# A change to a kernel

A Trainium2 kernel in Tile for eight cores. Each change is traced through the code before it is run; then its result is given, and at the end why.

## The inputs

From the reference program:

~~~python
kernel_name = 'mk_macaron_d1_jaxref_r4_e87e2b'
~~~

The reference program's inputs, by name, type and shape, before any split over the cores:

~~~text
L0_attn_x: bfloat16 [16, 512, 256]
L0_attn_Wq: bfloat16 [256, 1024]
L0_attn_bq: bfloat16 [1024]
L0_attn_Wkv: bfloat16 [256, 2048]
L0_attn_bkv: bfloat16 [2048]
L0_attn_Wo: bfloat16 [1024, 256]
L0_attn_bo: bfloat16 [256]
L0_ffn_slot_query: bfloat16 [1, 16, 256]
L0_ffn_d_Wq: bfloat16 [256, 256]
L0_ffn_d_Wk: bfloat16 [256, 256]
L0_ffn_d_Wv: bfloat16 [256, 256]
L0_ffn_d_Wo: bfloat16 [256, 256]
L0_ffn_d_bq: bfloat16 [256]
L0_ffn_d_bk: bfloat16 [256]
L0_ffn_d_bv: bfloat16 [256]
L0_ffn_d_bo: bfloat16 [256]
L0_ffn_c_Wq: bfloat16 [256, 256]
L0_ffn_c_Wk: bfloat16 [256, 256]
L0_ffn_c_Wv: bfloat16 [256, 256]
L0_ffn_c_Wo: bfloat16 [256, 256]
L0_ffn_c_bq: bfloat16 [256]
L0_ffn_c_bk: bfloat16 [256]
L0_ffn_c_bv: bfloat16 [256]
L0_ffn_c_bo: bfloat16 [256]
L0_ffn_e_ln_g: bfloat16 [16, 256]
L0_ffn_e_ln_b: bfloat16 [16, 256]
L0_ffn_e_W1: bfloat16 [16, 256, 1024]
L0_ffn_e_b1: bfloat16 [16, 1024]
L0_ffn_e_Wg: bfloat16 [16, 256, 1024]
L0_ffn_e_bg: bfloat16 [16, 1024]
L0_ffn_e_W2: bfloat16 [16, 1024, 256]
L0_ffn_e_b2: bfloat16 [16, 256]
~~~

## The kernel

This version passes the check below. Parts that the changes do not touch are left out, as marked.

~~~python
import contextlib
import numpy as np
import ml_dtypes
import concourse.bass as bass
from concourse import mybir
from concourse.replica_groups import get_cc_xor_peer_info
F32 = mybir.dt.float32
BF16 = mybir.dt.bfloat16
F16 = mybir.dt.float16
ACT = mybir.ActivationFunctionType
ALU = mybir.AluOpType
AX = mybir.AxisListType
GROUPS = [list(range(8))]
EXP_SET = "natural_log_exp_and_others"
ALL8 = ("core_a", "core_b", "hbm")
def input_shard_spec():
    spec = {"L0_attn_x": (ALL8, None, None)}
    for n, nd in (("ln_g", 2), ("ln_b", 2), ("W1", 3), ("b1", 2), ("Wg", 3), ("bg", 2), ("W2", 3), ("b2", 2)):
        spec["L0_ffn_e_" + n] = (ALL8,) + (None,) * (nd - 1)
    return spec
C_ID, C_NEG, C_BDM, C_SEL, C_FIRST = np.cumsum([0, 128, 128, 8, 16]).tolist()
C_BS, C_OBD, C_EX, C_CAUS, C_COS, C_SIN, C_END = np.cumsum([C_FIRST, 512, 128, 1024, 128, 512, 512]).tolist()
def _consts():
    p = np.arange(128)
    c = np.zeros((128, C_END), np.float32)
    c[:, C_ID:C_NEG] = np.eye(128)
    c[:, C_NEG:C_BDM] = -np.eye(128)
    c[:, C_BDM:C_SEL] = (p[:, None] // 16) == np.arange(8)[None, :]
    c[:, C_SEL:C_FIRST] = (p[:, None] % 16) == np.arange(16)[None, :]
    c[:, C_BS:C_OBD] = (p[:, None] == np.arange(512)[None, :] // 16) & (np.arange(512)[None, :] % 16 < 8)
    c[:, C_OBD:C_EX] = (p[:, None] // 16) == (p[None, :] // 16)
    c[:, C_CAUS:C_COS] = p[:, None] <= p[None, :]
    ang = (10000.0 ** (-2.0 * (p % 32) / 64.0))[:, None] * np.arange(512)[None, :]
    c[:, C_COS:C_SIN] = np.cos(ang)
    c[:, C_SIN:C_END] = np.where((p % 64) < 32, -1.0, 1.0)[:, None] * np.sin(ang)
    ex = c[:, C_EX:C_CAUS].reshape(128, 4, 2, 8, 16)
    for t in range(4):
        for i in range(2):
            for h in range(8):
                ex[t * 16 + 8 * i + h, t, i, h, :] = -1.0
    return c.astype(ml_dtypes.bfloat16)
class Bank:
    def __init__(self, tc):
        self.tc, self.first = tc, None
    def mm(self, out, lhsT, rhs, stop=False):
        nc = self.tc.nc
        i = nc.tensor.matmul(out, lhsT=lhsT, rhs=rhs, start=self.first is None, stop=stop, skip_group_check=True)
        if self.first is None:
            self.first = i
        else:
            self.tc.add_manual_dep(
                i.ins, self.first.ins.name,
                mybir.DependencyInfo(mybir.DependencyClass.NoSync, mybir.DependencyReason.DATA),
                reason="bank clear first",
            )
        return i
def kernel(tc, ins, outs):
    nc = tc.nc
    out = outs[0]
    I = {k[3:]: v.ap() if hasattr(v, "ap") and callable(v.ap) else v for k, v in ins.items()}
    zeros_d = nc.inline_tensor(np.zeros((128, 1024), ml_dtypes.bfloat16), name="zeros")
    consts_d = nc.inline_tensor(_consts(), name="consts")
    with tc.sbuf_pool(name="w", bufs=1) as W, tc.sbuf_pool(name="a", bufs=1) as A, \
            tc.sbuf_pool(name="tl", bufs=2) as TL, tc.sbuf_pool(name="t", bufs=1) as T, \
            tc.psum_pool(name="ps", bufs=2) as PS:
        def big():
            return PS.tile([128, 2, 512], F32, name="s", bufs=2)
        def otile():
            return PS.tile([128, 2, 512], F32, name="o", bufs=1)
        def gt(shape, dt=F32):
            return PS.tile(shape, dt, name="g", bufs=2)
        def bank():
            return Bank(tc)
        first = contextlib.ExitStack()
        HP = first.enter_context(tc.sbuf_pool(name="hp", bufs=1, reuse_waits="tile"))
        nc.scalar.preload_act_table_set(EXP_SET)
        x0 = [A.tile([128, 4, 256], BF16, name="x0_%d" % b) for b in range(2)]
        xd = I["attn_x"].rearrange("b (t p) d -> p b t d", p=128)
        cst = W.tile([128, C_END], BF16, name="cst")
        def load2(name, cols, eng, pool=W):
            t = pool.tile([128, 2, cols], BF16, name="w_" + name)
            eng.dma_start(out=t[:], in_=I[name].rearrange("(k p) n -> p k n", p=128))
            return t
        R_DQ, R_DV, R_DBO, R_N1 = 0, 2, 4, 6
        R_G, R_B, R_B2, R_CQ, R_CK, R_CV, R_BQ, R_BK, R_BV, R_N = (6 + np.cumsum([0, 4, 4, 4, 2, 2, 2, 8, 8, 8])).tolist()
        stg1 = A.tile([R_N1, 128], BF16, name="stg1")
        stg = A.tile([R_N - R_N1, 128], BF16, name="stg")
        cols = lambda nm: I[nm].rearrange("(r c) -> r c", c=128)
        ecols = lambda nm: I[nm].rearrange("e (r c) -> (e r) c", c=128)
        SY = nc.sync
        SY.dma_start(out=x0[0][:], in_=xd[:, 0])
        SY.dma_start(out=cst[:, 0:C_FIRST], in_=consts_d[:, 0:C_FIRST])
        dWk = load2("ffn_d_Wk", 256, SY, HP)
        slot = A.tile([16, 256], BF16, name="slot")
        SY.dma_start(out=slot[:], in_=I["ffn_slot_query"].rearrange("o s d -> (o s) d"))
        SY.dma_start(out=stg1[R_DQ:R_DQ + 2, :], in_=cols("ffn_d_bq"))
        dWq = load2("ffn_d_Wq", 256, SY, HP)
        SY.dma_start(out=stg1[R_DV:R_DV + 2, :], in_=cols("ffn_d_bv"))
        SY.dma_start(out=stg1[R_DBO:R_DBO + 2, :], in_=cols("ffn_d_bo"))
        SY.dma_start(out=x0[1][:], in_=xd[:, 1])
        dWv = load2("ffn_d_Wv", 256, SY)
        dWo = load2("ffn_d_Wo", 256, SY)
        for r0, n, src in ((R_G, 4, ecols("ffn_e_ln_g")), (R_B, 4, ecols("ffn_e_ln_b")), (R_B2, 4, ecols("ffn_e_b2")),
                           (R_CQ, 2, cols("ffn_c_bq")), (R_CK, 2, cols("ffn_c_bk")), (R_CV, 2, cols("ffn_c_bv")),
                           (R_BQ, 8, cols("attn_bq")), (R_BK, 16, cols("attn_bkv"))):
            SY.dma_start(out=stg[r0 - R_N1:r0 - R_N1 + n, :], in_=src)
        cWq = load2("ffn_c_Wq", 256, SY)
        eb = W.tile([32, 128], BF16, name="eb")
        SY.dma_start(out=eb[0:16, :], in_=ecols("ffn_e_b1"))
        SY.dma_start(out=eb[16:32, :], in_=ecols("ffn_e_bg"))
        SY.dma_start(out=cst[:, C_BS:C_OBD], in_=consts_d[:, C_BS:C_OBD])
        eW1 = W.tile([128, 2, 2, 1024], BF16, name="eW1")
        eWg = W.tile([128, 2, 2, 1024], BF16, name="eWg")
        eW2 = W.tile([128, 2, 8, 256], BF16, name="eW2")
        SY.dma_start(out=eW1[:], in_=I["ffn_e_W1"].rearrange("e (k p) f -> p e k f", p=128))
        SY.dma_start(out=eWg[:], in_=I["ffn_e_Wg"].rearrange("e (k p) f -> p e k f", p=128))
        cbo = A.tile([128, 256], BF16, name="cbo")
        SY.dma_start(out=cbo[:], in_=I["ffn_c_bo"].partition_broadcast(128))
        SY.dma_start(out=eW2[:], in_=I["ffn_e_W2"].rearrange("e (k p) f -> p e k f", p=128))
        cWk = load2("ffn_c_Wk", 256, SY)
        cWv = load2("ffn_c_Wv", 256, SY)
        cWo = load2("ffn_c_Wo", 256, SY)
        SY.dma_start(out=cst[:, C_OBD:], in_=consts_d[:, C_OBD:])
        wkv = I["attn_Wkv"].rearrange("(k p) n -> p k n", p=128)
        wqk = W.tile([128, 2, 2, 1024], BF16, name="wqk")
        SY.dma_start(out=wqk[:, 0], in_=I["attn_Wq"].rearrange("(k p) n -> p k n", p=128))
        SY.dma_start(out=wqk[:, 1], in_=wkv[:, :, 0:1024])
        aWv = W.tile([128, 2, 1024], BF16, name="aWv")
        SY.dma_start(out=aWv[:], in_=wkv[:, :, 1024:2048])
        aWo = W.tile([128, 8, 256], BF16, name="aWo")
        SY.dma_start(out=aWo[:], in_=I["attn_Wo"].rearrange("(k p) n -> p k n", p=128))
        abo = A.tile([1, 256], BF16, name="abo")
        SY.dma_start(out=abo[:], in_=I["attn_bo"].rearrange("(o d) -> o d", o=1))
        ident = cst[:, C_ID:C_NEG]
# ... lines 135 to 143 left out
        ident16 = W.tile([128, 128], F16, name="ident16")
        ident32 = W.tile([128, 128], F32, name="ident32")
        sel32 = W.tile([128, 16], F32, name="sel32")
# ... lines 147 to 149 left out
        epst = W.tile([128, 1], F32, name="epst")
        nc.vector.memset(epst[:], 1e-5)
        onet = W.tile([128, 1], F32, name="onet")
        nc.vector.memset(onet[:], 1.0)
        mean32 = W.tile([128, 128], F32, name="mean32")
        nc.vector.memset(mean32[:], 1.0 / 256.0)
        def split(pool, name, src, hp, eng=None, **kw):
            hi = pool.tile(list(src.shape), F16, name=name + "h", **kw)
            (eng or nc.vector.tensor_copy)(out=hi[:], in_=src)
            if not hp:
                return [hi]
            lo = pool.tile(list(src.shape), F16, name=name + "l", **kw)
            nc.vector.tensor_tensor(out=lo[:], in0=src, in1=hi[:], op=ALU.subtract)
            return [hi, lo]
        def terms(a, b):
            return [(x, y) for i, x in enumerate(a) for j, y in enumerate(b) if i + j < 2]
        def rstd_of(var_ap, n, name):
            ln = TL.tile([128, n], F32, name="ln" + name)
            p = var_ap.shape[0]
            nc.scalar.activation(out=ln[0:p], in_=var_ap, func=ACT.Ln, bias=epst[0:p, :])
            rs = TL.tile([128, n], F32, name="rs" + name)
            nc.scalar.activation(out=rs[0:p], in_=ln[0:p], func=ACT.Exp, scale=-0.5)
            return rs
        def layernorm_T(x, xnT, hp, pool=TL, ps=gt):
            dt = F32 if hp else xnT[0].dtype
            xn = pool.tile([128, 4, 256], dt, name="xn%d" % hp, bufs=1)
            def scale():
                st = TL.tile([128, 4, 6], F32, name="st")
                mv = TL.tile([128, 4, 2], F32, name="mv")
# ... lines 179 to 183 left out
                nb = TL.tile([128, 4], F32, name="nb")
# ... lines 185 to 209 left out
        def exchange(dst, src):
            with tc.collective(replica_groups=GROUPS, shared_outs=[dst[:]], sems=1) as cc:
                (recv,) = cc.sems
                inc = cc.remote_dma_broadcast_einops(dst[:], src[:], remote_sem=recv, rearrange="R p S f -> S p R f")
                cc.wait_inc(recv, inc, acquire=[dst[:]])
        B2 = range(2)
        def first_attention(x, b, xnT, hp, pool, VdL, S, ps=gt):
            np_ = 2 if hp else 1
            dAp = dA[:np_]
            mx = T.tile([128, 2], F16, name="mx", bufs=2)
            PT = [(T, pool)[n].tile([128, 4, 256], F16, name="PT%d" % n, bufs=2) for n in range(np_)]
            U = T.tile([128, 2, 128], F32, name="U", bufs=2)
            attn = S["attn"] = T.tile([128, 2, 16], F32 if hp else F16, name="attn%d" % hp, bufs=2)
            def peak():
                for i in range(2):
                    sp = ps([128, 512])
                    for k in range(2):
                        nc.tensor.matmul(sp[:], lhsT=dA[0][:, k, i * 128:(i + 1) * 128], rhs=xnT[0][:, k, :],
                                         start=k == 0, stop=k == 1)
                    nc.vector.tensor_reduce(out=mx[:, i:i + 1], in_=sp[:], axis=AX.X, op=ALU.max)
# ... lines 230 to 244 left out
            def weigh():
                sb_ = big()
                for t2 in range(2):
                    bk = bank()
                    for tt in range(2):
# ... lines 250 to 254 left out
                        for i in range(2):
                            bk.mm(o_[:, i * 128:(i + 1) * 128], mx[:, i:i + 1].broadcast_to([128, 128]), negI, stop=i == 1)
                    src = sb_[:, t2, :].rearrange("p (t c) -> p t c", t=2)
                    ts_ = slice(2 * t2, 2 * t2 + 2)
                    if hp:
                        P32 = pool.tile([128, 2, 256], F32, name="P32", bufs=2)
# ... lines 261 to 265 left out
            def mix():
                op = ps([128, 2, 129])
                rr = T.tile([128, 2], F32, name="rr", bufs=2)
# ... lines 269 to 277 left out
                for i in range(2):
                    nc.vector.scalar_tensor_tensor(
                        out=U[:, i, :].rearrange("p (h d) -> p h d", h=8),
                        in0=op[:, i, 0:128].rearrange("p (h d) -> p h d", h=8), scalar=rr[:, i:i + 1],
                        in1=bdm.unsqueeze(2).broadcast_to([128, 8, 16]), op0=ALU.mult, op1=ALU.mult)
            def gather_heads():
                ap_ = ps([128, 2, 16])
                for i in range(2):
                    nc.tensor.matmul(ap_[:, i, :], lhsT=U[:, i, :], rhs=sel32[:], start=True, stop=True)
                for i in range(2):
                    nc.vector.tensor_scalar(out=attn[:, i, :], in0=ap_[:, i, :], scalar1=bias[:, R_DV + i:R_DV + i + 1],
                                            scalar2=None, op0=ALU.add)
            return layernorm_T(x, xnT, hp, pool, ps) + [peak, values, weigh, mix, gather_heads]
        def send_slots(S, hp, ps=gt):
            np_ = 2 if hp else 1
            attnT = split(T, "attnT", S["attn"][:], True) if hp else [S["attn"]]
            ops = ps([128, 2, 16])
            bk = bank()
            for k in range(2):
                for i in range(2):
                    for n in range(np_):
                        bk.mm(ops[:, k, :], dWo[:, i, k * 128:(k + 1) * 128], attnT[n][:, i, :], stop=i == 1 and n == np_ - 1)
            o_s = T.tile([128, 8, 4], F32, name="o_s", bufs=2)
            nc.vector.tensor_tensor(out=o_s[:].rearrange("p r (k e) -> p k r e", k=2),
                                    in0=ops[:].rearrange("p k (r e) -> p k r e", e=2),
                                    in1=dcT[:].rearrange("p r k e -> p k r e"), op=ALU.add)
            S["o_r"] = A.tile([128, 8, 4], F32, name="o_r", bufs=2)
            exchange(S["o_r"], o_s)
        def experts(S, hp, ps=gt):
            np_ = 2 if hp else 1
            flat = lambda t: t[:].rearrange("p r k e -> p (r k e)")
            tl = {}
            def slot_norm():
                o_r = S["o_r"]
                orv = o_r[:].rearrange("p r (k e) -> p r k e", k=2)
                sq = T.tile([128, 8, 4], F32, name="sq")
# ... lines 314 to 320 left out
                m2 = T.tile([128, 16], F32, name="m2")
                var = T.tile([128, 16], F32, name="var")
                lnv = T.tile([128, 16], F32, name="lnv")
                rs = T.tile([128, 16], F32, name="rsx")
                cg = T.tile([128, 8, 4], F32, name="cg")
# ... lines 326 to 328 left out
                nc.scalar.activation(out=rs[:], in_=lnv[:], func=ACT.Exp, scale=-0.5)
                spread = lambda a: a.rearrange("p (r e) -> p r e", e=2).unsqueeze(2).broadcast_to([128, 8, 2, 2])
                cgv = cg[:].rearrange("p r (k e) -> p r k e", k=2)
                nc.vector.tensor_tensor(out=cgv, in0=orv, in1=spread(stp[:, 0, :]), op=ALU.subtract)
# ... lines 333 to 335 left out
                hT = tl["hT"] = T.tile([128, np_, 8, 2, 2], F16, name="hT%d" % hp)
                hp_ = [hT[:, n].rearrange("p r k e -> p (r k e)") for n in range(np_)]
                if hp:
                    h32 = T.tile([128, 8, 4], F32, name="h32")
# ... lines 340 to 345 left out
                obT = tl["obT"] = T.tile([128, 8, 4], F32, name="obT")
                nc.gpsimd.tensor_tensor(out=obT[:].rearrange("p r y -> p (r y)"), in0=o_r[:].rearrange("p r y -> p (r y)"),
                                        in1=flat(rep_["b2"]), op=ALU.add)
            def up():
                hT = tl["hT"]
                zp = tl["z"] = ps([128, 512 if hp else 256])
                zp = zp[:].rearrange("p (w e f n c) -> p w e f n c", w=2, e=2, f=8, n=np_)
                bk = bank()
                bk.mm(zp.rearrange("p w e f n c -> p (w e f) (n c)"), eb[:], bsel.rearrange("p (m c) -> p m c", c=16)[:, :, 0:8 * np_])
                for w, Wt in enumerate((eW1, eWg)):
                    for e in range(2):
                        for f in range(8):
                            for k in range(2):
                                bk.mm(zp[:, w, e, f], Wt[:, e, k, f * 128:(f + 1) * 128], hT[:, :, :, k, e], stop=k == 1)
            def silu():
                zp = tl["z"]
                if hp:
                    z = T.tile([128, 256], F32, name="z")
# ... lines 364 to 370 left out
                u = T.tile([128, 2, 128], F32, name="u")
# ... lines 372 to 376 left out
                ug = tl["ug"] = T.tile([128, np_, 2, 8, 8], F16, name="ug%d" % hp)
                gf = [ug[:, n].rearrange("p e f c -> p (e f c)") for n in range(np_)]
                if hp:
                    ug32 = T.tile([128, 128], F32, name="ug32")
# ... lines 381 to 385 left out
            def down():
# ... lines 387 to 393 left out
                y_s = T.tile([128, 8, 4], F32, name="y_s", bufs=2)
# ... lines 395 to 398 left out
                S["y_r"] = A.tile([128, 8, 4], F32, name="y_r", bufs=2)
                exchange(S["y_r"], y_s)
            return [slot_norm, up, silu, down]
        def project_q(xnT, hp, S):
            np_ = 2 if hp else 1
            qT = S["qT"] = [A.tile([128, 2, 512], F16, name="qT%d" % n, bufs=2) for n in range(np_)]
            qps = []
            def mm():
                qp2 = otile()
                for i in range(2):
                    qp = qp2[:, i, :]
                    qps.append(qp)
                    for k in range(2):
                        for n in range(np_):
                            nc.tensor.matmul(qp, lhsT=cWq[:, k, i * 128:(i + 1) * 128], rhs=xnT[n][:, k, :],
                                             start=k == 0 and n == 0, stop=k == 1 and n == np_ - 1)
            def add():
                for i, qp in enumerate(qps):
                    bq = bias[:, R_CQ + i:R_CQ + i + 1]
                    nc.scalar.activation(out=qT[0][:, i, :], in_=qp, func=ACT.Identity, bias=bq)
                    if hp:
                        nc.vector.scalar_tensor_tensor(out=qT[1][:, i, :], in0=qp, scalar=bq, in1=qT[0][:, i, :],
                                                       op0=ALU.add, op1=ALU.subtract)
            return mm, add
        def second_attention(S, b, x, x_out, hp):
            np_ = 2 if hp else 1
            tl = {}
            def keys_values():
                yv = S["y_r"][:].rearrange("p r (k e) -> p k r e", k=2)
                oT = [T.tile([128, 2, 16], F16, name="oT%d" % n) for n in range(np_)]
# ... lines 429 to 439 left out
                k32 = T.tile([128, 2, 16], F32 if hp else F16, name="k32_%d" % hp)
                v16 = T.tile([128, 2, 16], F16, name="v16")
# ... lines 442 to 446 left out
                def blocks(eng, nm, src):
                    t = T.tile([128, 2, 128], F16, name=nm)
                    eng.tensor_tensor(out=t[:].rearrange("p i (h s) -> p i h s", h=8),
                                      in0=src[:].unsqueeze(2).broadcast_to([128, 2, 8, 16]),
                                      in1=bdm.unsqueeze(1).unsqueeze(3).broadcast_to([128, 2, 8, 16]), op=ALU.mult)
                    return t
                tl["k"] = [blocks(nc.vector, "BDk%d" % n, kk[n]) for n in range(np_)]
                tl["v"] = blocks(nc.gpsimd, "BDv", v16)
            def row_max():
                s1 = big()
                s1v = s1[:].rearrange("p a (t c) -> p (a t) c", t=2)
                for t in range(4):
                    for i in range(2):
                        nc.tensor.matmul(s1v[:, t, i * 128:(i + 1) * 128],
                                         lhsT=S["qT"][0][:, i, t * 128:(t + 1) * 128], rhs=tl["k"][0][:, i, :],
                                         start=True, stop=True)
                    if t % 2 == 1:
                        a = t // 2
                        nc.vector.tensor_reduce(out=mx2[:, b, 32 * a:32 * a + 32],
                                                in_=s1[:, a].rearrange("p (n s) -> p n s", s=16), axis=AX.X, op=ALU.max)
            def max_T():
                mp = gt([128, 128], F16)
                nc.tensor.transpose(mp[:], mx2[:, b, :], ident16[:])
                mT = tl["mT"] = T.tile([128, 128], F16, name="mT")
                nc.vector.tensor_copy(out=mT[:], in_=mp[:])
                vop = gt([128, 2, 256])
                for i in range(2):
                    nc.tensor.matmul(vop[:, i, :], lhsT=tl["v"][:, i, :], rhs=cWo[:, i, :], start=True, stop=True)
                VO = tl["VO"] = T.tile([128, 2, 256], F16, name="VO")
                nc.vector.scalar_tensor_tensor(out=VO[:], in0=vop[:], scalar=0.5, in1=cbo[:].unsqueeze(1).broadcast_to([128, 2, 256]),
                                               op0=ALU.mult, op1=ALU.add)
            def probs():
                P = tl["P"] = T.tile([128, 2, 512], F16, name="PTc")
                s2 = big()
                for i in range(2):
                    bk = bank()
                    for bd_, q_ in terms(tl["k"], S["qT"]):
                        bk.mm(s2[:, i, :], bd_[:, i, :], q_[:, i, :])
                    for t in range(4):
                        bk.mm(s2[:, i, t * 128:(t + 1) * 128], expd[:, t, i, :], tl["mT"][:], stop=t == 3)
                    nc.scalar.activation(out=P[:, i, :], in_=s2[:, i, :], func=ACT.Exp)
            def normalise():
                P = tl["P"]
                lp = big()
                for i in range(2):
                    nc.tensor.matmul(lp[:, i, :], lhsT=onesBD, rhs=P[:, i, :], start=True, stop=True)
                    lnl = T.tile([128, 512], F32, name="lnl")
                    nc.scalar.activation(out=lnl[:], in_=lp[:, i, :], func=ACT.Ln)
                    rl = T.tile([128, 512], F16, name="rl", bufs=2)
                    nc.scalar.activation(out=rl[:], in_=lnl[:], func=ACT.Exp, scale=-1.0)
                    nc.vector.tensor_tensor(out=P[:, i], in0=P[:, i], in1=rl[:], op=ALU.mult)
            def finish():
                xp = big()
                for t2 in range(2):
                    bk = bank()
                    for i in range(2):
                        for tt in range(2):
                            t = 2 * t2 + tt
                            bk.mm(xp[:, t2, tt * 256:(tt + 1) * 256], tl["P"][:, i, t * 128:(t + 1) * 128], tl["VO"][:, i, :],
                                  stop=i == 1)
                    sl = slice(2 * t2, 2 * t2 + 2)
                    nc.vector.tensor_tensor(out=x_out[:, sl, :], in0=xp[:, t2, :].rearrange("p (t d) -> p t d", t=2),
                                            in1=x[:, sl, :], op=ALU.add)
            return [keys_values, row_max, max_T, probs, normalise, finish]
        def alt(shape, dt=F32):
            t = big()
            n = int(np.prod(shape[1:]))
            v = t[:].rearrange("p a c -> p (a c)")
            if dt != F32:
                v = v.bitcast(dt)
            v = v[:, 0:n]
            return v if len(shape) == 2 else v.rearrange("p (a c) -> p a c", a=shape[1])
        x1 = [A.tile([128, 4, 256], F32, name="x1_%d" % b) for b in B2]
# ... lines 520 to 523 left out
        slotT = HP.tile([128, 2, 16], BF16, name="slotT")
# ... lines 525 to 529 left out
        dWkT = HP.tile([128, 2, 256], BF16, name="dWkT")
        nc.vector.tensor_copy(out=dWkT[:], in_=wps[:])
        bias = W.tile([128, R_N], F32, name="bias")
# ... lines 533 to 540 left out
        qT16 = HP.tile([128, 2, 16], F32, name="qT16")
# ... lines 542 to 544 left out
        BDq = HP.tile([128, 2, 128], F32, name="BDq")
        for i in range(2):
            nc.vector.tensor_tensor(
                out=BDq[:, i, :].rearrange("p (h s) -> p h s", h=8),
                in0=qT16[:, i, :].unsqueeze(1).broadcast_to([128, 8, 16]),
                in1=bdm.unsqueeze(2).broadcast_to([128, 8, 16]), op=ALU.mult)
        BDq2 = split(HP, "BDq", BDq[:], True)
        aps = gt([128, 2, 256])
        bk = bank()
        for k in range(2):
            for i in range(2):
                for n, part in enumerate(BDq2):
                    bk.mm(aps[:, k, i * 128:(i + 1) * 128], dWkT[:, i, k * 128:(k + 1) * 128], part[:, i, :], stop=n == 1)
        dA = split(W, "dA", aps[:], True)
        Vd = [W.tile([128, 4, 2, 129], F16, name="Vd%d" % b) for b in B2]
        VdL = [HP.tile([128, 4, 2, 128], F16, name="VdL%d" % b) for b in B2]
        for b in B2:
            nc.gpsimd.memset(Vd[b][:, :, :, 128:129].rearrange("p t i o -> p (t i o)"), 1.0)
        dcT = W.tile([128, 8, 2, 2], F32, name="dcT")
        for k in range(2):
            nc.gpsimd.tensor_scalar(
                out=dcT[:, :, k], in0=slotT[:, k, :].rearrange("p (r e) -> p r e", e=2),
                scalar1=bias[:, R_DBO + k:R_DBO + k + 1], scalar2=None, op0=ALU.add)
        bps = gt([128, R_N - R_N1], BF16)
        nc.tensor.transpose(bps[:], stg[:], ident[0:R_N - R_N1, 0:R_N - R_N1])
        nc.vector.tensor_copy(out=bias[:, R_N1:R_N], in_=bps[:])
        rep_ = {}
        for nm, r0 in (("g", R_G), ("b", R_B), ("b2", R_B2)):
            rep_[nm] = W.tile([128, 8, 2, 2], F32, name="rep" + nm)
            for k in range(2):
                nc.gpsimd.tensor_copy(out=rep_[nm][:, :, k],
                                      in_=bias[:, r0 + k:r0 + 4:2].unsqueeze(1).broadcast_to([128, 8, 2]))
        mx2 = W.tile([128, 2, 128], F16, name="mx2")
        nc.gpsimd.memset(mx2[:], 0.0)
        nc.gpsimd.tensor_scalar(out=cbo[:], in0=cbo[:], scalar1=1.0 / 32.0, scalar2=None, op0=ALU.mult)
        xnT = [[A.tile([128, 2, 512], F16, name="xnT%d" % n, bufs=2) for n in range(2)] for b in B2]
        d0 = first_attention(x0[0], 0, xnT[0], True, HP, VdL[0], S1[0])
        d1 = first_attention(x0[1], 1, xnT[1], True, HP, VdL[1], S1[1], alt)
        e0, e1 = (experts(S1[b], True, ps) for b, ps in enumerate((gt, alt)))
        c0, c1 = (second_attention(S1[b], b, x0[b], x1[b], True) for b in B2)
        q0 = project_q(xnT[0], True, S1[0])
        q1 = project_q(xnT[1], True, S1[1])
        s0 = lambda: send_slots(S1[0], True)
        s1 = lambda: send_slots(S1[1], True, alt)
        def warm(k, src):
            wp = otile()
            for _ in range(k):
                nc.tensor.matmul(wp[:, 0, :], lhsT=ident, rhs=src, start=True, stop=True)
        def run(fs, src):
            for f in fs:
                if isinstance(f, int):
                    warm(f, src)
                else:
                    f()
        THREE = {mybir.EngineType.PE, mybir.EngineType.DVE, mybir.EngineType.Activation}
        d0[0]()
        d0[1]()
        with tc.manual_schedule(engines=THREE):
            run((d0[2], d1[0], d0[3], d0[4], d1[1], d0[5], d0[6], *q0, s0, d1[2], d1[3], e0[0], d1[4], e0[1], e0[2], d1[5],
                 e0[3], d1[6], s1, 2), eW1[:, 0, 0, 0:512])
        xn1T = [A.tile([128, 2, 512], BF16, name="xn1T%d" % b) for b in B2]
        n0, n1 = (layernorm_T(x1[b], [xn1T[b]], False) for b in B2)
        with tc.manual_schedule(engines=THREE):
            run((c0[0], 3, c0[1], 2, c0[2], c0[3], e1[0], c0[4], e1[1], c0[5], n0[0], q1[0], n0[1]),
                eW1[:, 0, 0, 0:512])
        first.close()
        x2 = [A.tile([128, 4, 256], F32, name="x2_%d" % b) for b in B2]
        Rall = [A.tile([128, 8, 2, 4], F32, name="Rall%d" % b) for b in B2]
        xn2T = [[A.tile([128, 2, 512], F16, name="xnT0", bufs=2)] for b in B2]
        x3 = [A.tile([128, 4, 256], BF16, name="x0_%d" % b) for b in B2]
        S2 = [{}, {}]
        OFF = [0, 512, 896, 1152, 1280]
        def qk_project(b, c, w, qk):
            pp = gt([128, 512])
            for k in range(2):
                nc.tensor.matmul(pp[:], lhsT=wqk[:, w, k, bass.ds(128 * c, 128)], rhs=xn1T[b][:, k, :], start=k == 0, stop=k == 1)
            nc.scalar.activation(out=qk[:, w, :], in_=pp[:], func=ACT.Identity, bias=bias[:, bass.ds((R_BQ, R_BK)[w] + c, 1)])
        def swap_halves(qs, qk):
            for h in range(4):
                g = h ^ 1
                nc.sync.dma_start(out=qs[32 * h:32 * h + 32], in_=qk[32 * g:32 * g + 32])
        def rotate(qr, qk, qs):
            nc.vector.tensor_tensor(out=qk[:], in0=qk[:], in1=cosT.unsqueeze(1).broadcast_to([128, 2, 512]), op=ALU.mult)
            nc.vector.tensor_tensor(out=qs[:], in0=qs[:], in1=sinT.unsqueeze(1).broadcast_to([128, 2, 512]), op=ALU.mult)
            nc.vector.tensor_tensor(out=qr[:], in0=qk[:], in1=qs[:], op=ALU.add)
        def v_project(Va, b, t, hf):
            vp = gt([128, 512])
            for k in range(2):
                nc.tensor.matmul(vp[:], lhsT=xn1T[b][:, k, t * 128:(t + 1) * 128],
                                 rhs=aWv[:, k, 512 * hf:512 * hf + 512], start=k == 0, stop=k == 1)
            nc.vector.tensor_copy(out=Va[:, t, 8 * hf:8 * hf + 8, 0:64], in_=vp[:].rearrange("p (h d) -> p h d", h=8))
        def to_OT(dst, c, Os):
            tp = gt([128, 512], BF16)
            for i in range(4):
                nc.tensor.transpose(tp[:, i * 128:(i + 1) * 128], Os[:, i].rearrange("p h d -> p (h d)"), ident)
            nc.vector.tensor_scalar(out=dst, in0=tp[:], scalar1=bias[:, bass.ds(R_BV + c, 1)], scalar2=None, op0=ALU.add)
        def out_begin(OT, cs):
            xp = big()
            bks = [bank(), bank()]
            for t in range(4):
                bks[t // 2].mm(xp[:, t // 2, (t % 2) * 256:(t % 2) * 256 + 256], causal[0:1, :], abo[:])
            out_more(OT, cs, xp, bks)
            return xp, bks
        def out_more(OT, cs, xp, bks):
            for t in range(4):
                for c in cs:
                    bks[t // 2].mm(xp[:, t // 2, (t % 2) * 256:(t % 2) * 256 + 256], OT[:, c, t * 128:(t + 1) * 128], aWo[:, c, :],
                                   stop=c == 7)
        def out_end(b, xp):
            for t2 in range(2):
                sl = slice(2 * t2, 2 * t2 + 2)
                nc.vector.tensor_tensor(out=x2[b][:, sl, :], in0=xp[:, t2, :].rearrange("p (t d) -> p t d", t=2),
                                        in1=x1[b][:, sl, :], op=ALU.add)
        def count_safe(b):
            R_ = Rall[b][:].rearrange("p c h i -> p (c h i)")
            hi_ok = TL.tile([128, 64], F32, name="hi_ok", bufs=1)
            nc.vector.tensor_scalar(out=hi_ok[:], in0=R_, scalar1=1e25, scalar2=None, op0=ALU.is_le)
            ok = TL.tile([128, 64], F32, name="ok", bufs=1)
            nc.vector.scalar_tensor_tensor(out=ok[:], in0=R_, scalar=1e-25, in1=hi_ok[:], op0=ALU.is_ge, op1=ALU.mult)
            okc = TL.tile([128, 2], F32, name="okc", bufs=1)
            nc.vector.tensor_reduce(out=okc[:, 0:1], in_=ok[:], axis=AX.X, op=ALU.min)
            nc.vector.memset(okc[:, 1:2], 1.0)
            okp = gt([128, 1])
            nc.tensor.matmul(okp[0:1, :], lhsT=okc[:, 0:1], rhs=okc[:, 1:2], start=True, stop=True)
            oki = TL.tile([1, 1], mybir.dt.int32, name="oki", bufs=2)
            nc.vector.tensor_copy(out=oki[:], in_=okp[0:1, :])
            return oki
        def with_max(b, oki, OT):
            n_ok = nc.values_load(oki[0:1, 0:1], min_val=0, max_val=128)
            with tc.If(n_ok < 128, preferred_fallthrough_block=False):
                with tc.sbuf_pool(name="tb%d" % b, bufs=1) as TB:
                    Vb = TB.tile([128, 4, 128], BF16, name="Vb")
                    qk = TB.tile([128, 2, 512], BF16, name="qkb")
                    qs = TB.tile([128, 2, 512], BF16, name="qsb")
                    qr = TB.tile([128, 2, 512], BF16, name="qrb")
                    Os = TB.tile([128, 4, 2, 64], BF16, name="Osb")
                    with tc.For_i(0, 8, 1) as c:
                        vp = gt([128, 512])
                        for t in range(4):
                            for k in range(2):
                                nc.tensor.matmul(vp[:, t * 128:(t + 1) * 128], lhsT=xn1T[b][:, k, t * 128:(t + 1) * 128],
                                                 rhs=aWv[:, k, bass.ds(128 * c, 128)], start=k == 0, stop=k == 1)
                        nc.vector.tensor_copy(out=Vb[:].rearrange("p t d -> p (t d)"), in_=vp[:])
                        for w in range(2):
                            qk_project(b, c, w, qk)
                        swap_halves(qs, qk)
                        rotate(qr, qk, qs)
                        for i in range(4):
                            for hh in range(2):
                                hs = slice(64 * hh, 64 * hh + 64)
                                sp = gt([128, 512])
                                nc.tensor.matmul(sp[:], lhsT=qr[hs, 0, i * 128:(i + 1) * 128], rhs=qr[hs, 1, :], start=True, stop=True)
                                sm = TB.tile([128, 512], F32, name="sm")
                                nc.vector.tensor_copy(out=sm[:], in_=sp[:])
                                nc.gpsimd.affine_select(out=sm[:], in_=sm[:], pattern=[[-1, 512]], compare_op=ALU.is_ge,
                                                        fill=-3.0e38, base=128 * i, channel_multiplier=1)
                                nm = TB.tile([128, 1], F32, name="nm")
                                nc.vector.tensor_reduce(out=nm[:], in_=sm[:], axis=AX.X, op=ALU.max)
                                nc.vector.tensor_scalar(out=sm[:], in0=sm[:], scalar1=nm[:], scalar2=None, op0=ALU.subtract)
                                ls = TB.tile([128, 1], F32, name="ls")
                                nc.scalar.activation(out=sm[:], in_=sm[:], func=ACT.Exp, scale=0.125, accum_out=ls[:])
                                lr = TB.tile([128, 1], F32, name="lr")
                                nc.vector.reciprocal(out=lr[:], in_=ls[:])
                                pn = TB.tile([128, 512], BF16, name="pn")
                                nc.vector.tensor_scalar(out=pn[:], in0=sm[:], scalar1=lr[:], scalar2=None, op0=ALU.mult)
                                tp = gt([128, 512], BF16)
                                for j in range(i + 1):
                                    nc.tensor.transpose(tp[:, j * 128:(j + 1) * 128], pn[:, j * 128:(j + 1) * 128], ident)
                                pt = TB.tile([128, 512], BF16, name="pt")
                                nc.vector.tensor_copy(out=pt[:, 0:128 * (i + 1)], in_=tp[:, 0:128 * (i + 1)])
                                op = gt([128, 64])
                                for j in range(i + 1):
                                    nc.tensor.matmul(op[:], lhsT=pt[:, j * 128:(j + 1) * 128], rhs=Vb[:, j, 64 * hh:64 * hh + 64],
                                                     start=j == 0, stop=j == i)
                                nc.vector.tensor_copy(out=Os[:, i, hh, :], in_=op[:])
                        to_OT(OT[:, bass.ds(c, 1), :].rearrange("p o t -> p (o t)"), c, Os)
                    xp, _ = out_begin(OT, range(8))
                    out_end(b, xp)
        od = out.rearrange("(r b) (t p) d -> b r p t d", b=2, p=128)
        pieces = ((0, 2), (2, 4))
        def gather(b, every):
            with tc.collective(replica_groups=GROUPS, shared_outs=[every[:]], sems=len(pieces), stream="gather",
                               alternate_barrier_sems=True) as cc:
                for (t0, t1), sem in zip(pieces, cc.sems):
                    dst = every[:, :, t0 * 256:t1 * 256]
                    for arm in tc.SwitchCoreId([mybir.EngineType.Pool], n=128):
                        me = arm.logical % 8
                        if me == 0:
                            if t0 == 0:
                                cc.wait_entry_barrier(synchronizes=[every[:]])
                            total = sum(bin(get_cc_xor_peer_info(arm.logical + r, r).peer_dma_mask).count("1") for r in range(1, 8))
                            cc.wait_inc(sem, total, acquire=[dst])
                        else:
                            to = get_cc_xor_peer_info(arm.logical, me)
                            cc.remote_dma(dst[:, me, :], x3[b][:, t0:t1, :].rearrange("p t d -> p (t d)"), remote_sem=sem,
                                          pid=to.peer_pid, routing_id=to.peer_routing_id, dma_engine_mask=to.peer_dma_mask)
        def store(b, every):
            ev = every[:].rearrange("p r (t d) -> p r t d", d=256)
            for t0, t1 in pieces:
                nc.sync.dma_start(out=od[b, 0, :, t0:t1], in_=x3[b][:, t0:t1, :])
                for t in range(t0, t1):
                    nc.sync.dma_start(out=od[b, 1:8, :, t].rearrange("r p d -> p r d"), in_=ev[:, 1:8, t])
        with tc.sbuf_pool(name="ta", bufs=2, reuse_waits="tile") as TA:
            Va = [TA.tile([128, 4, 16, 65], BF16, name="Va%d" % b, bufs=1) for b in B2]
            OTs = {}
            U_ = [(b, c) for b in range(2) for c in range(8)]
            st = {}
            def proj(u, w):
                if u < 16:
                    if w == 0:
                        st["qk", u] = TA.tile([128, 2, 512], BF16, name="qk", bufs=4)
                    qk_project(*U_[u], w, st["qk", u])
                    if w == 1:
                        st["qs", u] = TA.tile([128, 2, 512], BF16, name="qs", bufs=3)
                        swap_halves(st["qs", u], st["qk", u])
            def rot(u):
                if u < 16:
                    st["qr", u] = TA.tile([128, 2, 512], BF16, name="qr", bufs=3)
                    rotate(st["qr", u], st.pop(("qk", u)), st.pop(("qs", u)))
            def scores(u, js):
                if u >= 16:
                    return
                if js[0] == 0:
                    st["P", u] = TA.tile([128, 2, 1280], BF16, name="P")
                P, qr = st["P", u], st["qr", u]
                sp = big()
                o = 0
                for j in js:
                    n = 512 - 128 * j
                    for hh in range(2):
                        nc.tensor.matmul(sp[:, hh, o:o + n], lhsT=qr[64 * hh:64 * hh + 64, 1, j * 128:(j + 1) * 128],
                                         rhs=qr[64 * hh:64 * hh + 64, 0, j * 128:512], start=True, stop=True)
                    o += n
                nc.scalar.activation(out=P[:, :, OFF[js[0]]:OFF[js[-1] + 1]], in_=sp[:, :, 0:o], func=ACT.Exp, scale=0.125)
            def mask(u, j):
                if u < 16:
                    step = OFF[j + 1] - OFF[j]
                    if OFF[j] + 2 * step <= 1280:
                        v = st["P", u][:, :, OFF[j]:OFF[j] + 2 * step].rearrange("p h (a c) -> p h a c", a=2)[:, :, :, 0:128]
                        nc.gpsimd.tensor_tensor(out=v, in0=v, in1=causal.unsqueeze(1).unsqueeze(1).broadcast_to([128, 2, 2, 128]),
                                                op=ALU.mult)
                    else:
                        for jj in (j, j + 1):
                            v = st["P", u][:, :, OFF[jj]:OFF[jj] + 128]
                            nc.gpsimd.tensor_tensor(out=v, in0=v, in1=causal.unsqueeze(1).broadcast_to([128, 2, 128]), op=ALU.mult)
            def pv(u, i0, i1):
                if not 0 <= u < 16:
                    return
                b, c = U_[u]
                if i0 == 0:
                    st["o", u] = otile()
                    st["bk", u] = [bank(), bank()]
                op, P = st["o", u], st["P", u]
                for i in range(i0, i1):
                    for hh in range(2):
                        for j in range(i + 1):
                            st["bk", u][hh].mm(op[:, hh, 65 * i:65 * i + 65], P[:, hh, OFF[j] + (i - j) * 128:OFF[j] + (i - j + 1) * 128],
                                               Va[b][:, j, 2 * c + hh, :], stop=j == i)
                if i1 == 4:
                    ov = op[:, :, 0:260].rearrange("p h (i c) -> p h i c", c=65)
                    nc.vector.reciprocal(out=Rall[b][:, c], in_=ov[:, :, :, 64])
                    Os = st["Os", u] = TA.tile([128, 4, 2, 64], BF16, name="Os")
                    nc.vector.tensor_tensor(out=Os[:].rearrange("p i h d -> p h i d"), in0=ov[:, :, :, 0:64],
                                            in1=Rall[b][:, c].unsqueeze(3).broadcast_to([128, 2, 4, 64]), op=ALU.mult)
            def tr(u):
                if 0 <= u < 16:
                    b, c = U_[u]
                    if c == 0:
                        OTs[b] = TA.tile([128, 8, 512], BF16, name="OT", bufs=1)
                    to_OT(OTs[b][:, c, :], c, st.pop(("Os", u)))
                    if u == 7:
                        xp, _ = out_begin(OTs[0], range(8))
                        out_end(0, xp)
                    if u == 14:
                        st["xp"] = out_begin(OTs[1], range(7))
                    if u == 15:
                        out_more(OTs[1], (7,), *st["xp"])
                        out_end(1, st["xp"][0])
            vs = [(b, t, hf) for b in B2 for hf in range(2) for t in range(4)]
            def vstep(k=1):
                for _ in range(k):
                    if vs:
                        v_project(Va[vs[0][0]], *vs.pop(0))
            aside = []
            def side(k=1):
                for _ in range(k):
                    if aside:
                        f = aside.pop(0)
                        if f:
                            f()
            def step(n):
                scores(n, (0,))
                proj(n + 3, 0)
                rot(n + 2)
                side()
                scores(n, (1,))
                mask(n, 0)
                pv(n - 1, 0, 2)
                proj(n + 3, 1)
                side()
                scores(n, (2, 3))
                mask(n, 2)
                side()
                pv(n - 1, 2, 4)
                tr(n - 2)
                if n == 9:
                    st["oki"] = count_safe(0)
                side()
                vstep(2 if n < 2 else 0 if n < 5 else 1)
            for b in B2:
                nc.vector.memset(Va[b][:, :, :, 64:65].rearrange("p t i o -> p (t i o)"), 1.0)
            with tc.manual_schedule(engines=THREE):
                proj(0, 0)
                proj(0, 1)
                proj(1, 0)
                proj(1, 1)
                proj(2, 0)
                proj(2, 1)
                e1[2]()
                vstep(2)
                rot(0)
                q1[1]()
                vstep(2)
                e1[3]()
                rot(1)
            N = None
            aside += [N, N, c1[0], N, N, c1[1], N, c1[2], c1[3], N, c1[4], N, N, c1[5], n1[0], N, N, N, n1[1]]
            with tc.manual_schedule(engines={mybir.EngineType.PE}):
                for n in range(10):
                    step(n)
            assert not aside
            with_max(0, st["oki"], OTs[0])
            d = first_attention(x2[0], 0, xn2T[0], False, TL, None, S2[0])
            e0, e1 = (experts(S2[b], False) for b in B2)
            aside += [d[0], N, N, N, N, d[1], N, N, d[2], N, N, d[3], d[4], N, N, N, d[5], N, N, d[6], N,
                      lambda: send_slots(S2[0], False), N, N, N, N, e0[0], N, N, e0[1]]
            with tc.manual_schedule(engines={mybir.EngineType.PE}):
                for n in range(10, 18):
                    step(n)
                assert not aside
            oki = count_safe(1)
            with_max(1, oki, OTs[1])
        with tc.sbuf_pool(name="ev", bufs=1, reuse_waits="tile") as EV:
            every = [EV.tile([128, 8, 1024], BF16, name="every%d" % b) for b in B2]
            for ev in every:
                nc.sync.dma_start(out=ev[:], in_=zeros_d[:, :].unsqueeze(1).broadcast_to([128, 8, 1024]))
            d = first_attention(x2[1], 1, xn2T[1], False, TL, None, S2[1], alt)
            q0, q1 = (project_q(xn2T[b], False, S2[b]) for b in B2)
            c0, c1 = (second_attention(S2[b], b, x2[b], x3[b], False) for b in B2)
            with tc.manual_schedule(engines={mybir.EngineType.PE}):
                for f in (d[0], e0[2], e0[3], d[1], *q0, d[2], d[3], c0[0], d[4], c0[1], d[5], c0[2], d[6],
                          lambda: send_slots(S2[1], False), c0[3], q1[0], e1[0], c0[4], e1[1], q1[1], e1[2], c0[5], e1[3],
                          lambda: gather(0, every[0]), lambda: store(0, every[0]), *c1):
                    f()
            gather(1, every[1])
            store(1, every[1])
~~~

## The check

Each version is built for the chip and then run in the instruction-level simulator with its race detector on. The run must end, and the outputs must be finite and agree with the reference within bounds. A version can fail by a data race, a semaphore race, a deadlock, NaN or inf, wrong values, a read of memory that it has not written, or a refusal by the build. The simulator fills memory that was never written with NaN and refuses most reads of bytes that still belong to an earlier tile. Tile gives a tile its slot at its first write; tiles of one tag take their slots in the order in which the code first writes them, while other ready work may be reordered; a deadlock over slots is found when the kernel is built.

## Change 1, to the kernel above

~~~diff
--- before.py
+++ after.py
@@ -58,7 +58,6 @@
     nc = tc.nc
     out = outs[0]
     I = {k[3:]: v.ap() if hasattr(v, "ap") and callable(v.ap) else v for k, v in ins.items()}
-    zeros_d = nc.inline_tensor(np.zeros((128, 1024), ml_dtypes.bfloat16), name="zeros")
     consts_d = nc.inline_tensor(_consts(), name="consts")
     with tc.sbuf_pool(name="w", bufs=1) as W, tc.sbuf_pool(name="a", bufs=1) as A, \
             tc.sbuf_pool(name="tl", bufs=2) as TL, tc.sbuf_pool(name="t", bufs=1) as T, \
@@ -620,9 +619,9 @@
                 nc.tensor.matmul(pp[:], lhsT=wqk[:, w, k, bass.ds(128 * c, 128)], rhs=xn1T[b][:, k, :], start=k == 0, stop=k == 1)
             nc.scalar.activation(out=qk[:, w, :], in_=pp[:], func=ACT.Identity, bias=bias[:, bass.ds((R_BQ, R_BK)[w] + c, 1)])
         def swap_halves(qs, qk):
-            for h in range(4):
-                g = h ^ 1
-                nc.sync.dma_start(out=qs[32 * h:32 * h + 32], in_=qk[32 * g:32 * g + 32])
+            to, fr = (t[:].rearrange("(a h p) w c -> a h p w c", a=2, h=2) for t in (qs, qk))
+            for h in range(2):
+                nc.sync.dma_start(out=to[:, h], in_=fr[:, 1 - h])
         def rotate(qr, qk, qs):
             nc.vector.tensor_tensor(out=qk[:], in0=qk[:], in1=cosT.unsqueeze(1).broadcast_to([128, 2, 512]), op=ALU.mult)
             nc.vector.tensor_tensor(out=qs[:], in0=qs[:], in1=sinT.unsqueeze(1).broadcast_to([128, 2, 512]), op=ALU.mult)
@@ -740,10 +739,12 @@
                                           pid=to.peer_pid, routing_id=to.peer_routing_id, dma_engine_mask=to.peer_dma_mask)
         def store(b, every):
             ev = every[:].rearrange("p r (t d) -> p r t d", d=256)
-            for t0, t1 in pieces:
-                nc.sync.dma_start(out=od[b, 0, :, t0:t1], in_=x3[b][:, t0:t1, :])
-                for t in range(t0, t1):
-                    nc.sync.dma_start(out=od[b, 1:8, :, t].rearrange("r p d -> p r d"), in_=ev[:, 1:8, t])
+            for arm in tc.SwitchCoreId([mybir.EngineType.SP], n=128):
+                if arm.logical % 8 == 0:
+                    for t0, t1 in pieces:
+                        nc.sync.dma_start(out=od[b, 0, :, t0:t1], in_=x3[b][:, t0:t1, :])
+                        for t in range(t0, t1):
+                            nc.sync.dma_start(out=od[b, 1:8, :, t].rearrange("r p d -> p r d"), in_=ev[:, 1:8, t])
         with tc.sbuf_pool(name="ta", bufs=2, reuse_waits="tile") as TA:
             Va = [TA.tile([128, 4, 16, 65], BF16, name="Va%d" % b, bufs=1) for b in B2]
             OTs = {}
@@ -835,7 +836,7 @@
             def step(n):
                 scores(n, (0,))
                 proj(n + 3, 0)
-                rot(n + 2)
+                rot(n + 1)
                 side()
                 scores(n, (1,))
                 mask(n, 0)
@@ -856,19 +857,17 @@
             with tc.manual_schedule(engines=THREE):
                 proj(0, 0)
                 proj(0, 1)
+                e1[2]()
                 proj(1, 0)
                 proj(1, 1)
+                e1[3]()
                 proj(2, 0)
                 proj(2, 1)
-                e1[2]()
                 vstep(2)
                 rot(0)
-                q1[1]()
                 vstep(2)
-                e1[3]()
-                rot(1)
             N = None
-            aside += [N, N, c1[0], N, N, c1[1], N, c1[2], c1[3], N, c1[4], N, N, c1[5], n1[0], N, N, N, n1[1]]
+            aside += [q1[1], N, c1[0], N, N, c1[1], N, c1[2], c1[3], N, c1[4], N, N, c1[5], n1[0], N, N, N, n1[1]]
             with tc.manual_schedule(engines={mybir.EngineType.PE}):
                 for n in range(10):
                     step(n)
@@ -886,15 +885,13 @@
             with_max(1, oki, OTs[1])
         with tc.sbuf_pool(name="ev", bufs=1, reuse_waits="tile") as EV:
             every = [EV.tile([128, 8, 1024], BF16, name="every%d" % b) for b in B2]
-            for ev in every:
-                nc.sync.dma_start(out=ev[:], in_=zeros_d[:, :].unsqueeze(1).broadcast_to([128, 8, 1024]))
             d = first_attention(x2[1], 1, xn2T[1], False, TL, None, S2[1], alt)
             q0, q1 = (project_q(xn2T[b], False, S2[b]) for b in B2)
             c0, c1 = (second_attention(S2[b], b, x2[b], x3[b], False) for b in B2)
             with tc.manual_schedule(engines={mybir.EngineType.PE}):
                 for f in (d[0], e0[2], e0[3], d[1], *q0, d[2], d[3], c0[0], d[4], c0[1], d[5], c0[2], d[6],
                           lambda: send_slots(S2[1], False), c0[3], q1[0], e1[0], c0[4], e1[1], q1[1], e1[2], c0[5], e1[3],
-                          lambda: gather(0, every[0]), lambda: store(0, every[0]), *c1):
+                          lambda: gather(0, every[0]), c1[0], c1[1], lambda: store(0, every[0]), *c1[2:]):
                     f()
             gather(1, every[1])
             store(1, every[1])
~~~

### Trace

1. Hunks in order.
 - `zeros_d` goes.
 - `swap_halves`: four DMAs of 32 partitions become two over a view `(a h p) w c -> a h p w c` of `qs` and `qk` (tags "qs", "qk", [128, 2, 512] BF16).
 - `store`: its DMAs move into a `SwitchCoreId` on SP, run only where `arm.logical % 8 == 0`.
 - `step`: `rot(n + 2)` becomes `rot(n + 1)` (tags "qk", "qs", "qr").
 - Prologue: `e1[2]` and `e1[3]` move earlier, `rot(1)` goes, and `q1[1]` moves to the first entry of `aside` (tag "o", tag "qT").
 - Tail: the zero fill of `every` goes, and `c1[0]`, `c1[1]` come before `store(0, ...)`.

2. Zero fill: who writes each byte of `every` before a read? On core 0, `cc.remote_dma(dst[:, me, :], ...)` from me = 1..7 fills rows 1..7, columns 0:512 and then 512:1024, and `cc.wait_inc(sem, total, acquire=[dst])` acquires each piece. The only reads are `ev[:, 1:8, t]` with t in 0..3. Row 0 is neither filled nor read, because `od[b, 0, ...]` comes from `x3`. On cores 1 to 7 `store` now reads nothing of `every`. The removal of the zeros and the guarded `store` therefore go together.

3. Does `every` still get its slot safely, now that no DMA writes it first? The collective names `shared_outs=[every[:]]`, and core 0 calls `cc.wait_entry_barrier(synchronizes=[every[:]])` at t0 = 0. `exchange` has the same shape: `S["o_r"]` is first written by its collective, under `shared_outs=[dst[:]]`. The senders aim at `every` on core 0 through a declared shared output, so the space left by `TA` has an owner to wait for. No unordered write is shown by these lines.

4. Do cores 1 to 7 lose an output that counts? Formerly they stored their own `x3` to `od[b, 0]` and zeros to rows 1..7. That is not the whole gathered result, so a comparison against it could not have held on those cores. Only core 0 assembles the whole output. How an unwritten output on the others is examined is not printed, so a small doubt stays.

5. `rot(n + 1)`: is `qr` ready for `scores(n)`? The prologue does `rot(0)`. Step 0 does `rot(1)`, step 1 does `rot(2)`, and step 14 does `rot(15)`. `scores(15)` in step 15 finds it. `rot(16)` is stopped by `if u < 16`. At step 0, `proj(3, 0)` writes a fourth "qk" while 1 and 2 await rotation: at most units 0..3 in four slots, with 0 already rotated. For "qs" (3 slots), units 0, 1, 2 are written in the prologue; unit 3 is written by `proj(3, 1)` after `rot(1)`, and it takes the slot of unit 0, which `rot(0)` has released. "qr" holds at most units n and n+1, plus the preceding one. No slot cycle appears.

6. `q1[1]` moved: is the "o" tile, one slot, needed first by another writer? `q1[0]` fills it. No integer for `warm` follows `q1[0]` in that list. The next `otile()` is in `pv(0, 0, 2)` at step 1, since step 0 calls `pv(-1, ...)`, which returns. The first `side()` of step 0 runs `q1[1]`, which reads the tile and writes "qT0" and "qT1". `c1[1]`, the sixth entry, reads `S["qT"]` after that. The list keeps twenty entries against forty `side()` calls, so `assert not aside` holds.

7. `e1[2]` and `e1[3]` moved up: `e1[2]` reads `tl["z"]`, made by `e1[1]` in the preceding block. Between them stand only `proj(0, ...)` and `proj(1, ...)`, which use `gt`. The bodies of `silu` and `down` are partly left out. Their order relative to each other is kept, and `exchange(S["y_r"], y_s)` still precedes `c1[0]`, which reads `S["y_r"]`.

8. Tail: `c1[0]` reads `S2[1]["y_r"]`, sent by `e1[3]`, earlier in the same list. `store(0, ...)` still follows `gather(0, ...)`, and its DMAs read `x3[0]`, written by `c0[5]`. Each `nc.sync` operand is DRAM or SBUF. No cycle arises: the stores wait for the gather, and `c1[0]` and `c1[1]` do not read the stored data.

9. `swap_halves`: which partitions do the new operands name? A row of `qk` is 2 × 512 = 1024 BF16 elements, 2048 bytes. The split has a = 2 at 64 rows, h = 2 at 32 rows, and p = 32 at one row. For h = 0:
 - `to[:, 0]` starts at partition 0, with dims (64 rows, 2), (1 row, 32), (512, 2), (1, 512).
 - `fr[:, 1]` starts at partition 32 with the same steps.
 As flat indexing this copies 32..63 to 0..31 and 96..127 to 64..95; h = 1 does the reverse. The pairing equals the removed `g = h ^ 1`, and the shapes agree. The intention is right.

10. Can a DMA address that? The Trainium skill's DMA page states that an SBUF-side pattern whose non-leading dim steps whole partitions builds and runs but mis-addresses: the partition comes from dim 0 only, and later steps run inside that partition's row. Here dim 0 is a, and dim p steps one whole row, so both operands have the forbidden form. Its exemption, a destination walked through a DGE shape register, does not cover the SBUF source, and nothing printed uses such a register.

11. By that rule, h = 0 reads partitions 32 and 96 only, at offsets 0, 2048, ..., 31 × 2048 from the start of the `qk` tile: 64 KiB along each partition. The tile owns 2 KiB there. At p = 1 the read is already past the tile; the four "qk" slots together hold 8 KiB, so p = 31 lies beyond all of them. The write likewise runs 62 KiB past `qs` in partitions 0 and 64, over unrelated tiles. The remaining rows of `qs` receive nothing from these copies.

12. When is it first met? The first call is `proj(0, 1)` in the prologue, before the first `rotate`. At that time only unit 0's "qk" has been written among the four slots, so the over-run read meets bytes that are unwritten or belong to other tiles. `rotate` then reads all 128 partitions of `qs[:]`, most of which no DMA wrote. Wrong values would come later than such a read.

13. Weighing. The `rot` shift, the moved `e1`, `q1` and `c1` calls and the removed zeros close by steps 2 to 8, apart from the doubt of step 4. The partition-splitting DMA is the fault that ranks first, on every schedule, in the first unit. A simulator that takes the pattern as flat indexing would let it through, which keeps a real chance of passing. A refusal at build is less likely, since the page says that the form builds. The forecast is an access outside the tile, met as a read of memory not written or not its own.

Verdict before the run: it reads memory that it has not written, or goes out of bounds (chance of passing: 37 in 100).

### Result

The version read memory that it had not written, or went out of bounds.

~~~text
concourse.bass_interp.WorkerFailure: Worker process crashed during simulation: 1 (exit code 1), 2 (exit code 1), 3 (exit code 1), 4 (exit code 1), 5 (exit code 1), 6 (exit code 1), 7 (exit code 1), 8 (exit code 1)
Worker 1 raised ValueError: qk_1022: access pattern [[65536, 2], [1, 32768]] at element offset 32768, with 2-byte elements, spans bytes [0, 65536) of each partition, counted from the tensor's first byte there, but the tensor's bytes there are [0, 2048). On trn2 a run past the end does not wrap into the next partition: it lands on whatever is allocated after the tensor in the same one. Keep the access inside the tensor, or allocate one tensor that covers the whole range
(The other workers' errors are in this exception's `raised`, and on stderr.)
~~~

## Trying a fix

Steps 9 to 11 found it. Tensor `qk_1022` is the source `fr[:, 1]`: offset 32768 elements is 32 rows of 1024, partition 32; [65536, 2] is a's 64 rows; [1, 32768] is p, w and c merged, 65536 bytes against 2048. Four DMAs, each with its partitions in dim 0, are needed.

~~~diff
--- before.py
+++ after.py
@@ -620,7 +620,7 @@
             nc.scalar.activation(out=qk[:, w, :], in_=pp[:], func=ACT.Identity, bias=bias[:, bass.ds((R_BQ, R_BK)[w] + c, 1)])
         def swap_halves(qs, qk):
-            to, fr = (t[:].rearrange("(a h p) w c -> a h p w c", a=2, h=2) for t in (qs, qk))
-            for h in range(2):
-                nc.sync.dma_start(out=to[:, h], in_=fr[:, 1 - h])
+            for h in range(4):
+                g = h ^ 1
+                nc.sync.dma_start(out=qs[32 * h:32 * h + 32], in_=qk[32 * g:32 * g + 32])
         def rotate(qr, qk, qs):
             nc.vector.tensor_tensor(out=qk[:], in0=qk[:], in1=cosT.unsqueeze(1).broadcast_to([128, 2, 512]), op=ALU.mult)
~~~

Each copy now steps one row in dim 0 over 32 partitions and stays inside 2048 bytes, and the four together write all 128 partitions of `qs`. The first fault may have hidden another: `every` is now first written by the gather, over space that `TA` leaves, and cores 1 to 7 leave `out` unwritten. The shifted `rot` keeps within its slots. Those two doubts hold the chance down. Chance of passing: 66 in 100.

The patched version passed the check.

The pass confirms that the copies were what stopped the run, and that the guarded `store`, `every` without zeros and `rot(n + 1)` meet the check alongside the mended copies; none was run alone, and the patched version was not run on a chip. The patch cures the fault: every copy keeps its 32 partitions in dim 0. It gives up the change's folding of four DMAs into two.

## Why change 1 failed

The deciding rule is on the Trainium skill's DMA page: a DMA takes the partition from dim 0 only, and a run past the tensor's end does not wrap into the next partition. Before the change, each copy's slice of 32 partitions was dim 0 itself, so it stayed inside its row. A run on a chip would go wrong too: the page reports such a DMA on trn2 reading and writing unrelated SBUF bytes (this kernel not run there).

The trace in hindsight. The forecast was right, and steps 9 to 11 decided it. Step 6 is false at "twenty entries": the `aside` list holds nineteen. Its forty `side()` calls are right, four in each of ten steps, so its conclusion on `assert not aside` stands. Step 7 is false at "Between them stand only `proj(0, ...)` and `proj(1, ...)`": `c0[5]`, `n0[0]`, `q1[0]` and `n0[1]` also stand between `e1[1]` and `e1[2]`, and `proj(1, ...)` comes after `e1[2]`. Neither slip touches the fault.

Step 12 supposed a read of unwritten bytes; the run stopped on the extent of the access itself, before any byte was judged. Step 13's doubt, that flat indexing might let the pattern through, is settled. Step 4's doubt is settled for this check: the patched version keeps the guarded `store` and passed. Step 7 rested partly on left-out bodies.

To carry over. When several SBUF-side DMAs over partition blocks are folded into one by `rearrange`, check that dim 0 alone carries the partitions and that the merged later dims, in bytes, stay within the tensor's row. The page exempts a destination walked through a DGE shape register, whose later dims may step partitions.
